# A change to a kernel

A Trainium2 kernel in raw Bass. Each change is traced through the code before it is run; then its result is given, and at the end why.

## The inputs

From the reference program:

~~~python
kernel_name = 'mk_xattn_ffn_d1_seqx_r4_08d96b'
~~~

The reference program's inputs, by name, type and shape:

~~~text
x: float32 [16, 256, 256]
ctx_1024: float32 [16, 256, 256]
L0_xattn_w_q: float32 [256, 256]
L0_xattn_w_k: float32 [256, 256]
L0_xattn_w_v: float32 [256, 256]
L0_xattn_w_o: float32 [256, 256]
L0_ffn_q_node_w: float32 [15, 256]
L0_ffn_q_node_b: float32 [15]
L0_ffn_q_w1: float32 [16, 256, 64]
L0_ffn_q_b1: float32 [16, 64]
L0_ffn_q_w2: float32 [16, 64, 256]
L0_ffn_q_b2: float32 [16, 256]
L0_ffn_k_node_w: float32 [15, 256]
L0_ffn_k_node_b: float32 [15]
L0_ffn_k_w1: float32 [16, 256, 64]
L0_ffn_k_b1: float32 [16, 64]
L0_ffn_k_w2: float32 [16, 64, 256]
L0_ffn_k_b2: float32 [16, 256]
L0_ffn_v_node_w: float32 [15, 256]
L0_ffn_v_node_b: float32 [15]
L0_ffn_v_w1: float32 [16, 256, 64]
L0_ffn_v_b1: float32 [16, 64]
L0_ffn_v_w2: float32 [16, 64, 256]
L0_ffn_v_b2: float32 [16, 256]
~~~

## The kernel

This version passes the check below. Parts that the changes do not touch are left out, as marked.

~~~python
from contextlib import ExitStack
import concourse.bass as bass
import numpy as np
from concourse import mybir
FP, BF, FR, I32 = mybir.dt.float32, mybir.dt.bfloat16, mybir.dt.float32r, mybir.dt.int32
ALU, ACT, AX = mybir.AluOpType, mybir.ActivationFunctionType, mybir.AxisListType
P = 128
NB, S, D = 16, 256, 256
T = S // P
C = D // P
NH = 16
DK = D // NH
HQ = 32 // DK
PARTS = 4
KS = PARTS * DK
TREES, LEAVES, NODES, HID = 3, 16, 15, 64
TL = TREES * LEAVES
RUN = P
NTOK = NB * S
BLOCKS = (NTOK - LEAVES) // RUN + LEAVES
BLOCKS += -BLOCKS % 8
ROWS = BLOCKS * RUN
EPS = 1e-5
WIDE = 3
Q_FACTOR = (2.0 ** 126, 2.0 ** 80, 2.0 ** 34), (2.0 ** -12, 2.0 ** -58, 2.0 ** -104)
K_FACTOR = (-2.0 ** -103, -2.0 ** -57, -2.0 ** -11), (-2.0 ** 35, -2.0 ** 81, -2.0 ** 127)
KN = KS + (P + WIDE - 1) // WIDE
KM = KN + 2
SC = DK ** -0.5
SC2 = D ** -0.5
PAIRS = NH // 2
STACKS = 4
QP, KP = 3, 2
UNLOADS = 16 * (QP + KP)
LAG = 3
RING = 3
SLOTS = 0, 1, 2, 4, 5, 6
NAL = 25
PIECES = 4
FIRST = 8
U = 4
UP = 8
KB = 13
XB = 8
QB = XB // 2
AHEAD = 2
TABLE2 = 3, 7
PAIRB = BLOCKS // 2
QUADB = BLOCKS // 4
W2, B1 = C * HID, C * HID + D
WROW = B1 + 1
def build(nc, x, ctxT, wqT, wkT, wvT, woT, nodeT, nodeb, leafw1, leafw2, out):
    ctx = ExitStack()
    scope = ExitStack()
    with ctx:
        def sb(name, shape, dt=FP, at=ctx):
            return at.enter_context(nc.sbuf_tensor(name, shape, dt))
        def sem(name):
            return ctx.enter_context(nc.semaphore(name))
        def sems(name, n=2):
            return [sem(f"{name}{i}") for i in range(n)]
        xs_dram = [nc.dram_tensor(f"xs_dram{t}", [ROWS, D], FP, kind="Internal").ap() for t in range(TREES)]
        parts_dram = [nc.dram_tensor(f"parts_dram{i}", [2, C, QP, P, S], FP, kind="Internal").ap() for i in range(2)]
        ys_dram = [nc.dram_tensor(f"ys_dram{t}", [ROWS, D], FP, kind="Internal").ap() for t in range(TREES)]
        x1_dram = nc.dram_tensor("x1_dram", [NTOK, D], FP, kind="Internal").ap()
        ident = sb("ident", [P, P])
# ... lines 67 to 71 left out
        wl0 = sb("wl0", [P, LEAVES, WROW])
# ... lines 73 to 78 left out
        smask, lidx, npg, npsum, first, moved, delta, dstep, inside0, inside1, owner, owned = (
            sb(n, [P, TL]) for n in ("smask", "lidx", "npg", "npsum", "first", "moved", "delta", "dstep",
                                     "inside0", "inside1", "owner", "owned"))
# ... lines 82 to 89 left out
        pairs = [ctx.enter_context(nc.psum_tensor(f"banks{i}", [P, 2, 512], FP)) for i in range(4)]
        banks = [pairs[i // 2][:, i % 2, :] for i in range(8)]
        def at(name, shape, dt=FP):
            return sb(name, shape, dt, scope)
# ... lines 94 to 124 left out
        g2 = at("g2", [P, T * TREES, NODES, 2])
        l2, l3 = at("l2", [P, T * TREES, 4]), at("l3", [P, T * TREES, 8])
        oh = [at(f"oh{i}", [P, T * TREES * LEAVES], BF) for i in range(2)]
        xn2s = [at(f"xn2s{i}", [P, T, D]) for i in range(RING)]
        b2raw, zero = at("b2raw", [P, TREES, D]), at("zero", [P, 3 * D])
        scope.close()
        tables = sb("tables", [P, 2 * LEAVES * WROW])
        wl = [wl0[:]] + [tables[:, t * LEAVES * WROW:(t + 1) * LEAVES * WROW].rearrange("p (l n) -> p l n", l=LEAVES)
                         for t in range(2)]
        wb1 = [sb(f"wb1{i}", [P, 2, W2]) for i in range(UP)]
        wb2 = [sb(f"wb2{i}", [P, WROW - W2]) for i in range(UP)]
        xb = [sb(f"xb{i}", [P, 4, D]) for i in range(QB)]
        xbT = [sb(f"xbT{i}", [P, C, 4, P]) for i in range(2)]
        hT = [sb(f"hT{i}", [P, 2, P]) for i in range(2)]
        yb = [sb(f"yb{i}", [P, 4, D]) for i in range(QB)]
        q_all, k_all = (sb(n, [P, NB, T * D]) for n in ("q_all", "k_all"))
        carved = [0]
        def carve(n, *shape):
            first = carved[0]
            carved[0] += n
            assert carved[0] <= 2 * LEAVES * WROW
            part = tables[:, first:first + n]
            return part.rearrange("p (t d) -> p t d", t=shape[0]) if shape else part
        vr = [carve(T * D, T) for _ in range(U)]
        qT, kT = ([carve(C * S) for _ in range(2)] for _ in "qk")
        pr = [carve(T * S, T) for _ in range(2)]
        prT = [carve(T * S, T) for _ in range(2)]
        m2, mb2, sum2, rsum2 = ([carve(T) for _ in range(2)] for _ in range(4))
# ... lines 153 to 177 left out
        (xbT_ps, xbT_sb, h_ps, h_sb, y_ps, y_sb, w_cp, b2_zero, b2_in, b2_hi, b2_lo, b2_sb, pmod_sb, sel_sb2) = (
            sem(n) for n in ("xbT_ps xbT_sb h_ps h_sb y_ps y_sb w_cp b2_zero b2_in b2_hi b2_lo b2_sb pmod_sb "
                             "sel_sb2").split())
        xb_in, y_out = sems("xb_in", QB), sems("y_out", QB)
        xb_first = sem("xb_first")
        q_in, k_in, k_late = sem("q_in"), sem("k_in"), sems("k_late", NB - KB)
# ... lines 184 to 188 left out
        def ge(eng, semaphore, value):
            if not isinstance(value, int) or value > 0:
                eng.wait_ge(semaphore, value)
        def apart(eng):
            eng.sem_inc(passed)
        def pipeline(step):
            for b in range(NB + 3):
                step(b, b // 2, b % 2)
        def zero_from(b):
            return 3 * (b + 2) if b <= 4 else 18 + 2 * (b - 4)
        def by_page(ap):
            return ap.rearrange("(s g) d -> s g d", g=BLOCKS)
        def al(m, k):
            return NAL * m + k
        def scattered(eng, tree, m):
            eng.wait_ge(scat[tree][m % RING], 16 * T * (m // RING + 1))
        def lag(b):
            return LAG + 1 if b < NB - 1 else LAG
        def st_banks(b, p):
            return S_BANKS if PAIRS * b + p >= PAIRS * (NB - 2) + 5 and p % 2 == 1 else ST_BANKS
        def has(b, k):
            return 0 <= b + k < NB
        def upto(b, k):
            return min(b + k + 1, NB)
        def ge_edge(eng, semaphore, b, k):
            ge(eng, semaphore, upto(b, k))
        NCONST = 3
        WARM, FILL, FILL_K, FILL_X = 36, 6, 24, 8
        IDLE = 14, 24, 30, 8, 16, 70, 24
        NALC = 11
        S_BANKS, ST_BANKS, W_BANKS, G6, G7 = pairs[0], pairs[1], banks[4:6], banks[6], banks[7]
        block = ctx.enter_context(nc.Block())
        @block.sync
        def _(sp):
            def load_x(b, s):
                ge(sp, xn_done, T * (b - 1))
                sp.dma_start(xt[s][:], x[bass.ds(b * S, S), :].rearrange("(t p) d -> p t d", p=P)).then_inc(x_in[s], 16)
            def load_c(b, s):
                ge(sp, v_ps, b - 1)
                sp.dma_start(ct[s][:], ctxT[bass.ds(b * D, D), :].rearrange("(c p) k -> p c k", p=P)).then_inc(c_in[s], 16)
            def load_xr(b, s):
                ge(sp, x1_sb, b - 1)
                sp.dma_start(xr[s][:], x[bass.ds(b * S, S), :].rearrange("(t p) d -> p t d", p=P)).then_inc(xr_in[s], 16)
            def landed(n):
                return 16 * STACKS * n
            def unload(b, n, s, m):
                hi, lo, hi_sem, lo_sem = ((q_hi, q_lo, qh_sb, ql_sb), (k_hi, k_lo, kh_sb, kl_sb))[m]
                if m == 0:
                    for r in range(4):
                        ge(sp, stacked[r][s], landed(n))
                sp.wait_ge(hi_sem, b + 1)
                sp.wait_ge(lo_sem, b + 1)
                for r, part in enumerate((hi, lo, hi) if m == 0 else (hi, lo)):
                    sp.dma_start(parts_dram[s][m, :, r].rearrange("c p k -> p c k"), part[s][:].bitcast(FP)).then_inc(unloaded[s], 16)
            def stack(b, s, r, ms=(0, 1)):
                ge(sp, st_ps, PAIRS * (b - 2) + 2 * r + 2)
                c, par = r // HQ, r % HQ
                hs = slice(4 * r, 4 * r + 4)
                for m, full in enumerate((q4, k4)):
                    src = parts_dram[s][m, c].rearrange("r (d e n) k -> e (r d) (n k)", e=HQ, n=4)[par]
                    if m in ms:
                        for x in range(2):
                            first = x * DK if m == 0 else 0
                            sp.dma_start(full[s][2 * DK * x:2 * DK * (x + 1), hs, :].bitcast(FP).rearrange("p h k -> p (h k)"),
                                         src[first:first + 2 * DK, :]).then_inc(stacked[r][s], 16)
            def zero_pages(b):
                k = 3 if b <= 3 else 2
                done = zeroed_first if b <= 3 else zeroed[b % 2]
                for tree in range(TREES):
                    sp.dma_start(by_page(xs_dram[tree])[:, zero_from(b):zero_from(b + 1), :],
                                 zero[:, 0:k * D].rearrange("p (r d) -> p r d", d=D)).then_inc(done, 16)
            def zero_after(b):
                sp.wait_ge(zeroed[b % 2], 16 * TREES * ((b - 4) // 2))
                zero_pages(b)
            def load_table(t, k):
                ls = slice(k * LEAVES // PIECES, (k + 1) * LEAVES // PIECES)
                sp.dma_start(wl[t][:, ls, 0:W2], leafw1[t, :, ls, :]).then_inc(wt_late[t], 16)
                for half in (0, HID):
                    sp.dma_start(wl[t][half:half + HID, ls, W2:WROW], leafw2[t, 0:HID, ls, :]).then_inc(wt_late[t], 16)
            def first_weights(k):
                ls = slice(k * LEAVES // FIRST, (k + 1) * LEAVES // FIRST)
                sp.dma_start(wl0[:, ls, 0:W2], leafw1[0, :, ls, :]).then_inc(wt_late[0], 16)
                for half in (0, HID):
                    sp.dma_start(wl0[half:half + HID, ls, W2:WROW], leafw2[0, 0:HID, ls, :]).then_inc(wt_late[0], 16)
                if k == 0:
                    sp.wait_ge(b2_zero, 1)
                    for row in range(0, P, 32):
                        sp.dma_start(b2raw[row:row + LEAVES, :, :],
                                     leafw2[:, HID, :, 0:D].rearrange("t l d -> l t d")).then_inc(b2_in, 16)
            def step(b, n, u):
                if b == NB - 1:
# ... lines 280 to 352 left out
            def quad_rows(ap, q):
                return by_page(ap)[:, 4 * q:4 * q + 4, :]
            def load_quad(q):
                ge(sp, xbT_ps, q - QB + 1)
                rows = quad_rows(xs_dram[q // QUADB], q % QUADB)
                if q == 0:
                    sp.dma_start(xb[0][:, 0:2, :], rows[:, 0:2, :]).then_inc(xb_first, 16)
                    sp.dma_start(xb[0][:, 2:4, :], rows[:, 2:4, :]).then_inc(xb_in[0], 16)
                else:
                    sp.dma_start(xb[q % QB][:], rows).then_inc(xb_in[q % QB], 16)
            def store_quad(q):
                sp.wait_ge(y_sb, q + 1)
                sp.dma_start(quad_rows(ys_dram[q // QUADB], q % QUADB), yb[q % QB][:]).then_inc(y_out[q % QB], 16)
            sp.wait_ge(zeroed[0], 16 * TREES * 8)
            sp.wait_ge(zeroed[1], 16 * TREES * 7)
# ... lines 368 to 382 left out
            def rows(ap, b):
                return ap[bass.ds(b * S, S), :].rearrange("(t p) d -> p t d", p=P)
            def load_x1r(i, u):
                b = i * U + u
                ge(sp, res_sb, T * (b - U + 1))
                sp.dma_start(x1r[u][:], rows(x1_dram, b)).then_inc(x1r_in[u], 16)
            def store_final(i, u):
                b = i * U + u
                sp.wait_ge(res_sb, T * (b + 1))
                sp.dma_start(rows(out, b), res[u][:]).then_inc(r_out[u], 16)
# ... lines 393 to 404 left out
        def _(pe):
            mm = nc.tensor.matmul
            def project(ps, w, actT):
                for o in range(C):
                    for c in range(C):
                        last = mm(ps[:, o * S:o * S + S], w[:, c, o * P:o * P + P], actT(c),
                                  start=(c == 0), stop=(c == C - 1))
                return last
            def scores(b, n, u, j):
                if j % 2 == 0:
                    pe.wait_ge(stacked[j // 2][1 - u], 16 * STACKS * (n + 1 + u))
                if j == 0 and b == 0:
                    pe.wait_ge(k_rows[1], 1)
                    pe.wait_ge(q_rows[1], 1)
                ge(pe, max_sb, PAIRS * (b + 1) + j)
                for e in range(2):
                    t, ps, q, k = 2 * j + e, S_BANKS[:, e, :], q4[1 - u], k4[1 - u]
                    mm(ps[:, 0:S], q[0:KN, t, P:S], k[0:KN, t, :], start=True, stop=True)
                    last = mm(ps[:, S:S + P], q[0:KN, t, 0:P], k[0:KN, t, 0:P], start=True, stop=True)
                last.then_inc(s_ps, 1)
            def scores_T(b, u, p):
                if p == 0:
                    pe.wait_ge(m_row, 32 * (b + 1))
                turn = PAIRS * b + p
                ge(pe, exp_sb, turn if turn < PAIRS * (NB - 2) + 5 else turn - 1)
                for e in range(2):
                    t, ps, q, k = 2 * p + e, st_banks(b, p)[:, e, :], q4[u], k4[u]
                    mm(ps[:, 0:S], k[0:KM, t, 0:P], q[0:KM, t, :], start=True, stop=True)
                    last = mm(ps[:, S:S + P], k[0:KM, t, P:S], q[0:KM, t, P:S], start=True, stop=True)
                last.then_inc(st_ps, 1)
# ... lines 435 to 449 left out
            def rows_of(b, par):
                pe.wait_ge(nd_sb, HQ * (b - 1) + par + 1)
                for t in range(T):
                    for c in range(C):
                        last = nc.tensor.transpose(W_BANKS[par][:, (t * C + c) * P:(t * C + c) * P + P],
                                                   nd[par][:, c * S + t * P:c * S + t * P + P], ident[:])
                last.then_inc(ndT_ps, 1)
            def rank(b, u):
                pe.wait_ge(oh_sb, b - 2)
                ge(pe, ml_sb, upto(b, 0))
                o = oh[1 - u]
                mm(G6[:, 128:128 + TL], trib[:], o[:, 0:TL], start=True, stop=True)
                mm(G6[:, 192:192 + TL], trib[:], o[:, TL:2 * TL], start=True, stop=False)
                mm(G6[:, 192:192 + TL], onesb[:], o[:, 0:TL], start=False, stop=True)
                mm(G6[:, 256:256 + TL], onesb[:], o[:, 0:TL], start=True, stop=False)
                mm(G6[:, 256:256 + TL], onesb[:], o[:, TL:2 * TL], start=False, stop=True
                   ).then_inc(rank_ps, 1)
            def maxima_T(b, u):
                pe.wait_ge(max_sb, PAIRS * (b + 1))
                ge(pe, xnT_sb, upto(b, 2))
                ge_edge(pe, sc_sb, b, -3)
                for t in range(T):
                    last = nc.tensor.transpose(G6[0:NH, t * P:t * P + P], mneg[u][:, t, :], ident[:])
                last.then_inc(mT_ps, 1)
            def warm(n):
                for _ in range(n):
                    mm(S_BANKS[:, 0, 0:P], onesb[:], onesb[:], start=True, stop=True)
# ... lines 477 to 592 left out
            def transpose_in(b):
                pe.wait_ge(xn_done, T * (b + 1))
                ge(pe, xnT_sb, b)
                for t in range(T):
                    for c in range(C):
                        last = nc.tensor.transpose(G6[:, c * S + t * P:c * S + t * P + P],
                                                   xn[b % 2][:, t, c * P:c * P + P], ident[:])
                last.then_inc(xnT_ps, 1)
# ... lines 601 to 637 left out
            pe.wait_ge(leafdiag_sb, TREES)
            pe.wait_ge(x1_sb, NB)
            mm(G7[:, 0:TREES * BLOCKS], onesb[:], leafdiag[:].rearrange("p r b -> p (r b)"),
               start=True, stop=True).then_inc(leaf_ps, 1)
            warm(IDLE[6])
            Q = TREES * QUADB
            def block_T(q):
                w = q % QB
                if q == 0:
                    pe.wait_ge(xb_first, 16)
                else:
                    pe.wait_ge(xb_in[w], 16 * (q // QB + 1))
                ge(pe, xbT_sb, q)
                for m in range(4):
                    if q == 0 and m == 2:
                        pe.wait_ge(xb_in[0], 16)
                    for c in range(C):
                        last = nc.tensor.transpose(banks[c][:, m * P:m * P + P], xb[w][:, m, c * P:c * P + P], ident[:])
                last.then_inc(xbT_ps, 1)
            def block_h(q):
                pe.wait_ge(xbT_sb, q + 1)
                pe.wait_ge(w_cp, 8 * (q + 1))
                ge(pe, h_sb, 2 * (q - 1))
                for r in range(2):
                    for c in range(C):
                        for e in range(2):
                            last = mm(banks[2 + q % 2][e * HID:(e + 1) * HID, r * P:r * P + P],
                                      wb1[(2 * q + r) % UP][:, e, c * HID:c * HID + HID], xbT[q % 2][:, c, 2 * e + r, :],
                                      start=(c == 0), stop=(c == C - 1))
                last.then_inc(h_ps, 1)
            def block_out(q):
                pe.wait_ge(h_sb, 2 * (q + 1))
                ge(pe, y_sb, q - 1)
                if q == 0:
                    pe.wait_ge(b2_sb, 2 * TREES)
                    pe.wait_ge(sel_sb2, 1)
                for r in range(2):
                    for e in range(2):
                        half = slice(e * HID, (e + 1) * HID)
                        mm(pairs[2 + q % 2][:, e, r * D:r * D + D], hT[q % 2][half, r, :],
                           wb2[(2 * q + r) % UP][half, 0:D], start=True, stop=False)
                    for e in range(2):
                        half, page = slice(e * HID, (e + 1) * HID), 4 * q + 2 * e + r
                        last = mm(pairs[2 + q % 2][:, e, r * D:r * D + D], sel[half, page:page + 1].to_broadcast([HID, P]),
                                  b2t[half, q // QUADB, :], start=False, stop=True)
                last.then_inc(y_ps, 1)
            block_T(0)
            block_T(1)
            block_h(0)
            for q in range(Q):
                if q + 2 < Q:
                    block_T(q + 2)
                if q + 1 < Q:
                    block_h(q + 1)
                block_out(q)
            pe.wait_ge(y_sb, Q)
            def transposes(i, u):
                b = i * U + u
                if b == 0:
                    pe.wait_ge(q_in, 16 * NB * T)
                    pe.wait_ge(k_in, 16 * KB * T)
                if b >= KB:
                    pe.wait_ge(k_late[b - KB], 16 * T)
                for ps, src, done, free in ((banks[0], q_all, tq_ps, qT_sb), (banks[1], k_all, tk_ps, kT_sb)):
                    ge(pe, free, b)
                    for t in range(T):
                        for c in range(C):
                            last = nc.tensor.transpose(ps[:, c * S + t * P:c * S + t * P + P],
                                                       src[:, b, t * D + c * P:t * D + c * P + P], ident[:])
                    last.then_inc(done, 1)
            def scores(i, u):
                b, w = i * U + u, u % 2
                pe.wait_ge(qT_sb, b + 1)
                pe.wait_ge(kT_sb, b + 1)
                ge(pe, e2_sb, T * (b - 1))
                for t in range(T):
                    for c in range(C):
                        last = mm(banks[2 + w][:, t * S:t * S + S], qT[w][:, c * S + t * P:c * S + t * P + P],
                                  kT[w][:, c * S:c * S + S], start=(c == 0), stop=(c == C - 1))
                last.then_inc(s2_ps, 1)
            def probs_T(i, u):
                b, w = i * U + u, u % 2
                pe.wait_ge(e2_sb, T * (b + 1))
                ge(pe, pT_sb, b - 1)
                for qt in range(T):
                    for kt in range(T):
                        last = nc.tensor.transpose(banks[4 + w][:, kt * S + qt * P:kt * S + qt * P + P],
                                                   pr[w][:, qt, kt * P:kt * P + P], ident[:])
                last.then_inc(pT_ps, 1)
            def values(i, u):
                b, w = i * U + u, u % 2
                pe.wait_ge(pT_sb, b + 1)
                pe.wait_ge(v_in[u], 32 * (i + 1))
                ge(pe, res_sb, T * (b - 1))
                for t in range(T):
                    for kt in range(T):
                        last = mm(banks[6 + w][:, t * D:t * D + D], prT[w][:, kt, t * P:t * P + P], vr[u][:, kt, :],
                                  start=(kt == 0), stop=(kt == T - 1))
                last.then_inc(o_ps, 1)
            def finals(i, more):
                for u in range(U):
                    if u + 2 < U or more:
                        transposes(i + (u + 2) // U, (u + 2) % U)
                    probs_T(i, u)
                    if u + 1 < U or more:
                        scores(i + (u + 1) // U, (u + 1) % U)
                    values(i, u)
# ... lines 745 to 752 left out
        def _(act):
            def exps(b, p):
                act.wait_ge(st_ps, PAIRS * b + p + 1)
                if p % 2 == 0:
                    ge(act, pv_ps, 4 * (b - 1) + p // 2 + 1)
                nc.scalar.activation(pt[:, 2 * p:2 * p + 2, :], st_banks(b, p)[:, :, 0:S + P], ACT.Exp,
                                     scale=SC).then_inc(exp_sb, 1)
            def weighed(b, par):
                act.wait_ge(pv_ps, 4 * (b - 1) + 3 + par)
                ge(act, ndT_ps, HQ * (b - 2) + par + 1)
                nc.scalar.copy(nd[par][:], W_BANKS[par][:]).then_inc(nd_sb, 1)
            def step(b, n, u):
                for j in range(PAIRS):
                    if j == 0 and has(b, -1) and b < NB:
                        exps(b - 1, 4)
                    if j == 0 and has(b, 2):
                        act.wait_ge(xnT_ps, b + 3)
                        ge(act, q_ps, b + 2)
                        nc.scalar.copy(xnT[:], G6[:]).then_inc(xnT_sb, 1)
                    if j == 2 and has(b, 2):
                        act.wait_ge(q_ps, b + 3)
                        ge(act, unloaded[u], UNLOADS * (n + 1))
                        nc.scalar.copy(q_hi[u][:].rearrange("p c k -> p (c k)"), G7[:]).then_inc(qh_sb, 1)
                    if j == 3 and has(b, -1):
                        weighed(b, 0)
                    if j == 7 and has(b, -1):
                        act.wait_ge(aT_ps, b)
                        ge(act, wo_ps, b - 1)
                        nc.scalar.copy(aT[:], W_BANKS[1][:]).then_inc(aT_sb, 1)
                    if j == 4 and has(b, 2):
                        act.wait_ge(k_ps, b + 3)
                        nc.scalar.copy(k_hi[u][:].rearrange("p c k -> p (c k)"), G7[:]).then_inc(kh_sb, 1)
                    if j == 5 and has(b, -1):
                        weighed(b, 1)
                    if j == 5 and has(b, -2):
                        act.wait_ge(xn2T_ps, b - 1)
                        ge(act, node_ps, b - 2)
                        nc.scalar.copy(xn2T[:], G6[:]).then_inc(xn2T_sb, 1)
                    if j == 6 and has(b, 1):
                        act.wait_ge(v_ps, b + 2)
# ... lines 793 to 809 left out
            for dst, src, landed in ((wk, wkT, wk_in), (wq, wqT, wq_in), (wv, wvT, weights), (wo, woT, weights)):
                act.dma_start(dst[:], src.rearrange("(c p) n -> p c n", p=P)).then_inc(landed, 16)
            act.dma_start(ndT[:], nodeT.rearrange("(c p) n -> p c n", p=P)).then_inc(weights, 16)
            for t in range(T):
                act.dma_start(ndb[:, t, :], nodeb.to_broadcast([P, TREES * NODES])).then_inc(weights, 16)
            def high(part, ps, ready, count, done):
                act.wait_ge(ready, count)
                nc.scalar.copy(part[:].rearrange("p c k -> p (c k)"), ps[:]).then_inc(done, 1)
            def ramp():
                act.wait_ge(k_factor, 8)
# ... lines 820 to 822 left out
                act.wait_ge(xnT_ps, 1)
                nc.scalar.copy(xnT[:], G6[:]).then_inc(xnT_sb, 1)
                high(q_hi[0], G7, q_ps, 1, qh_sb)
                high(k_hi[1], W_BANKS[1], k_ps, 2, kh_sb)
                act.wait_ge(xnT_ps, 2)
                nc.scalar.copy(xnT[:], G6[:]).then_inc(xnT_sb, 1)
                high(q_hi[1], G7, q_ps, 2, qh_sb)
                act.wait_ge(vp_ones, 2)
                act.wait_ge(v_ps, 1)
                nc.scalar.copy(vp[0][:].rearrange("p t h c -> p (t h) c")[:, :, 0:DK],
                               G7[:].rearrange("p (m c) -> p m c", c=DK)).then_inc(v_sb, 1)
            ramp()
            pipeline(step)
            def copy_xT(q):
                act.wait_ge(xbT_ps, q + 1)
                ge(act, h_ps, q - 1)
                nc.scalar.copy(xbT[q % 2][:].rearrange("p c m k -> p c (m k)"), pairs[0][:]).then_inc(xbT_sb, 1)
            def relu(q):
                act.wait_ge(h_ps, q + 1)
                ge(act, y_ps, q - 1)
                for r in range(2):
                    nc.scalar.activation(hT[q % 2][:, r, :], banks[2 + q % 2][:, r * P:r * P + P], ACT.Relu,
                                         bias=wb2[(2 * q + r) % UP][:, D:D + 1]).then_inc(h_sb, 1)
            def copy_y(q):
                act.wait_ge(y_ps, q + 1)
                ge(act, y_out[q % QB], 16 * (q // QB))
                nc.scalar.copy(yb[q % QB][:].rearrange("p (e r) d -> p e (r d)", e=2), pairs[2 + q % 2][:]).then_inc(y_sb, 1)
            Q = TREES * QUADB
            copy_xT(0)
            copy_xT(1)
            relu(0)
            for q in range(Q):
                if q + 2 < Q:
                    copy_xT(q + 2)
                if q + 1 < Q:
                    relu(q + 1)
                copy_y(q)
            def copy_qT(i, u):
                b = i * U + u
                act.wait_ge(tq_ps, b + 1)
                ge(act, s2_ps, b - 1)
                nc.scalar.copy(qT[u % 2][:], banks[0][:]).then_inc(qT_sb, 1)
            def exps(i, u):
                b, w = i * U + u, u % 2
                act.wait_ge(mb2_sb, b + 1)
                ge(act, pT_ps, b - 1)
                ge(act, rs2_sb, b - 1)
                for t in range(T):
                    nc.scalar.activation(pr[w][:, t, :], banks[2 + w][:, t * S:t * S + S], ACT.Exp, scale=SC2,
                                         bias=mb2[w][:, t:t + 1], accum_out=sum2[w][:, t:t + 1]).then_inc(e2_sb, 1)
            def finals(i, more):
                for u in range(U):
                    if u + 2 < U or more:
                        copy_qT(i + (u + 2) // U, (u + 2) % U)
                    if u + 1 < U or more:
                        exps(i + (u + 1) // U, (u + 1) % U)
# ... lines 879 to 886 left out
        def _(v):
            def norm_in(b, n, s):
                v.wait_ge(x_in[s], 16 * (n + 1))
                for t in range(T):
                    nc.vector.bn_stats(st1[:, t, :], xt[s][:, t, :]).then_inc(stats1, 1)
                v.wait_ge(stats1, T * (b + 1))
                ge(v, rstd1, b)
                apart(v)
                for t in range(T):
                    nc.vector.bn_aggr(mv1[:, t, :], st1[:, t, :]).then_inc(aggr1, 1)
            def norm_out(b, s):
                v.wait_ge(rstd1, b + 1)
                ge(v, xnT_ps, b - 1)
                for t in range(T):
                    nc.vector.tensor_scalar(xn[s][:, t, :], xt[s][:, t, :], mv1[:, t, 0:1], rs1[:, t:t + 1],
                                            ALU.subtract, ALU.mult).then_inc(xn_done, 1)
            def divide(b, par):
                v.wait_ge(ndT_ps, HQ * (b - 1) + par + 1)
                heads = W_BANKS[par][:].rearrange("p (m c) -> p m c", c=32)
                nc.vector.reciprocal(rden[par][:], heads[:, :, DK]).then_inc(rden_sb, 1)
                v.wait_ge(rden_sb, HQ * (b - 1) + par + 1)
                ge(v, aT_ps, b - 1)
                nc.vector.tensor_tensor(arow[:].rearrange("p t (c e g k) -> p (t c) e g k", c=C, e=HQ, g=4)[:, :, par],
                                        heads.rearrange("p (x g) c -> p x g c", g=4)[:, :, :, 0:DK],
                                        rden[par][:].rearrange("p (x g) -> p x g", g=4).unsqueeze(3).to_broadcast(
                                            [P, T * C, 4, DK]),
                                        ALU.mult).then_inc(a_sb, 1)
            def low_part(b, u, hi, lo, hi_sem, lo_sem):
                v.wait_ge(hi_sem, b + 3)
                nc.vector.tensor_tensor(lo[u][:].rearrange("p c k -> p (c k)"), G7[:],
                                        hi[u][:].bitcast(FP).rearrange("p c k -> p (c k)"),
                                        ALU.subtract).then_inc(lo_sem, 1)
            def residual(b, n, u):
                v.wait_ge(wo_ps, b - 1)
                v.wait_ge(xr_in[u], 16 * n)
                ge(v, x1_out[u], 16 * (n - 1))
                ge(v, xn2_sb, T * (b - 2))
                nc.vector.tensor_tensor(x1[u][:].rearrange("p t d -> p (t d)"), G7[:],
                                        xr[u][:].rearrange("p t d -> p (t d)"), ALU.add).then_inc(x1_sb, 1)
            def max_rows(b):
                v.wait_ge(mT_ps, b + 1)
                ge(v, m_row, 32 * b)
                nc.vector.tensor_copy(m_hi[0:NH, :], G6[0:NH, 0:S]).then_inc(mh_sb, 1)
                v.wait_ge(mh_sb, b + 1)
                nc.vector.tensor_tensor(m_lo[0:NH, :], G6[0:NH, 0:S], m_hi[0:NH, :].bitcast(FP), ALU.subtract).then_inc(ml_sb, 1)
            def residual_stats(b, u):
                v.wait_ge(x1_sb, b - 1)
                for t in range(T):
                    nc.vector.bn_stats(st2[:, t, :], x1[u][:, t, :]).then_inc(stats2, 1)
                v.wait_ge(stats2, T * (b - 1))
                ge(v, rstd2, b - 2)
                apart(v)
                for t in range(T):
                    nc.vector.bn_aggr(mv2[:, t, :], st2[:, t, :]).then_inc(aggr2, 1)
# ... lines 941 to 994 left out
            def output_bias(t):
                if t == 0:
                    v.wait_ge(b2_in, 16 * 4)
                    v.wait_ge(v_ps, NB)
                    nc.vector.tensor_scalar(pmod_i[:], pgno_i[:], 5, None, ALU.logical_shift_right).then_inc(pmod_sb, 1)
                    v.wait_ge(pmod_sb, 1)
                    nc.vector.scalar_tensor_tensor(pmod[:], pmod_i[:], -32.0, pgno[:], ALU.mult, ALU.add).then_inc(pmod_sb, 1)
# ... lines 1002 to 1008 left out
            def tree(b, n, u):
# ... lines 1010 to 1013 left out
                scr = sc[:].rearrange("p t (r m) -> p (t r) m", m=NODES)
                nc.vector.tensor_scalar(g2[:, :, :, 1], scr, 0.0, None, ALU.is_ge).then_inc(g_step, 1)
                nc.vector.tensor_scalar(g2[:, :, :, 0], scr, 0.0, None, ALU.is_lt).then_inc(g_step, 1)
                v.wait_ge(g_step, 2 * (b - 1))
                R = T * TREES
                src = g2[:, :, 0, :]
                for lvl, (dst, done) in enumerate(((l2[:], lvl2), (l3[:], lvl3),
# ... lines 1021 to 1026 left out
                    nc.vector.tensor_tensor(dst.rearrange("p r (m e) -> p r m e", e=2),
                                            src.unsqueeze(3).to_broadcast([P, R, m, 2]),
                                            g2[:, :, m - 1:2 * m - 1, :], ALU.mult).then_inc(done, 1)
                    if done is not oh_sb:
                        v.wait_ge(done, b - 1)
                    src = dst
            def allocate(m, j):
                s = m % 2
                tt, ts, stt = nc.vector.tensor_tensor, nc.vector.tensor_scalar, nc.vector.scalar_tensor_tensor
                def by_half(tile):
                    return tile[:].unsqueeze(1).to_broadcast([P, T, TL])
# ... lines 1038 to 1095 left out
            def low(hi, lo, ps, hi_sem, count, lo_sem):
                v.wait_ge(hi_sem, count)
                nc.vector.tensor_tensor(lo[:].rearrange("p c k -> p (c k)"), ps[:],
                                        hi[:].bitcast(FP).rearrange("p c k -> p (c k)"), ALU.subtract).then_inc(lo_sem, 1)
            def first_maxima(j):
                v.wait_ge(s_ps, j + 1)
                two = ST_BANKS if j % 2 else S_BANKS
                for t, cols in ((1, slice(0, S)), (0, slice(S, S + P))):
                    last = nc.vector.tensor_reduce(mneg[0][:, t, 2 * j:2 * j + 2], two[:, :, cols],
                                                   axis=AX.X, op=ALU.max, negate=True)
                last.then_inc(max_sb, 1)
# ... lines 1107 to 1137 left out
            v.wait_ge(pmod_sb, 2)
            nc.vector.tensor_scalar(sel[:], G7[:, 0:TREES * BLOCKS], pmod[:, 0:1], None, ALU.is_equal).then_inc(sel_sb2, 1)
            v.wait_ge(leaves, 1)
            def take_weights(tree, i, u):
                q, r = u // 2, u % 2
                if u == 0:
                    v.load(leaf_of, blockleaf[0:1, bass.ds(2 * XB * i, 2 * XB)])
                if r == 0:
                    ge(v, y_ps, i * QB + q - UP // 2 + 1)
                for e in range(2):
                    half, page = slice(e * HID, (e + 1) * HID), 4 * q + 2 * e + r
                    leaf = v.snap(leaf_of[page], min_val=0, max_val=LEAVES - 1)
                    here = wl[tree][:, bass.ds(leaf, 1), :].rearrange("p o n -> p (o n)")
                    nc.vector.tensor_copy(wb1[u % UP][:, e, :], here[:, 0:W2]).then_inc(w_cp, 1)
                    nc.vector.tensor_copy(wb2[u % UP][half, :], here[half, W2:WROW]).then_inc(w_cp, 1)
            leaf_of = [v.alloc_register(f"leaf_of{n}") for n in range(2 * XB)]
            K = PAIRB // XB
            for tree in range(TREES):
                v.wait_ge(wt_late[tree], 48 * (FIRST if tree == 0 else PIECES))
                for u in range(XB):
                    take_weights(tree, tree * K, u)
# ... lines 1159 to 1161 left out
            def copy_kT(i, u):
                b = i * U + u
                v.wait_ge(tk_ps, b + 1)
                ge(v, s2_ps, b - 1)
                nc.vector.tensor_copy(kT[u % 2][:], banks[1][:]).then_inc(kT_sb, 1)
            def maxima(i, u):
                b, w = i * U + u, u % 2
                v.wait_ge(s2_ps, b + 1)
                nc.vector.tensor_reduce(m2[w][:], banks[2 + w][:].rearrange("p (t k) -> p t k", t=T), axis=AX.X,
                                        op=ALU.max, negate=True).then_inc(m2_sb, 1)
                v.wait_ge(m2_sb, b + 1)
                ge(v, e2_sb, T * (b - 1))
                nc.vector.tensor_scalar(mb2[w][:], m2[w][:], SC2, None, ALU.mult).then_inc(mb2_sb, 1)
            def copy_pT(i, u):
                b, w = i * U + u, u % 2
                v.wait_ge(pT_ps, b + 1)
                ge(v, o_ps, b - 1)
                nc.vector.tensor_copy(prT[w][:].rearrange("p t k -> p (t k)"), banks[4 + w][:]).then_inc(pT_sb, 1)
                nc.vector.reciprocal(rsum2[w][:], sum2[w][:]).then_inc(rs2_sb, 1)
            def finish(i, u):
                b, w = i * U + u, u % 2
                v.wait_ge(rs2_sb, b + 1)
                v.wait_ge(o_ps, b + 1)
                v.wait_ge(x1r_in[u], 16 * (i + 1))
                ge(v, r_out[u], 16 * i)
                for t in range(T):
                    nc.vector.scalar_tensor_tensor(res[u][:, t, :], banks[6 + w][:, t * D:t * D + D],
                                                   rsum2[w][:, t:t + 1], x1r[u][:, t, :],
                                                   ALU.mult, ALU.add).then_inc(res_sb, 1)
            def finals(i, more):
                for u in range(U):
                    if u + 2 < U or more:
                        copy_kT(i + (u + 2) // U, (u + 2) % U)
                    copy_pT(i, u)
                    if u + 1 < U or more:
                        maxima(i + (u + 1) // U, (u + 1) % U)
                    finish(i, u)
# ... lines 1199 to 1206 left out
        def _(gp):
            pool = nc.gpsimd
            pool.memset(ident[:], 0.0).then_inc(ident_ok, 1)
            pool.memset(onesb[:], 1.0).then_inc(ones_ok, 1)
            pool.memset(mhalf[:], -0.5).then_inc(ident_ok, 1)
# ... lines 1212 to 1215 left out
            def half(ap, h):
                return ap[:, h * P:h * P + P]
# ... lines 1218 to 1233 left out
            def factors_q():
                pool.memset(qw, 0.0).then_inc(q_factor, 1)
                for i in range(WIDE):
                    gp.wait_ge(q_factor, 1 + 2 * i)
                    for h in range(T):
                        pool.affine_select(out=half(qw, h), in_=half(qw, h), compare_op=ALU.not_equal, fill=Q_FACTOR[h][i],
                                           base=WIDE * KS - i, pattern=[[1, P]], channel_multiplier=-WIDE
                                           ).then_inc(q_factor, 1)
            factors_k()
            def late_consts():
                for tile, value in ((cnt[0], 0.0), (pages[0], 0), (ends[0], 0.0), (shift[0], 0.0), (owner, 0.0), (smask, 1.0)):
                    pool.memset(tile[:], value).then_inc(alloc_const, 1)
                pool.iota(pgno_i[:], pattern=[[0, 1]], base=0, channel_multiplier=1).then_inc(alloc_const, 1)
                pool.iota(lidx_i[:], pattern=[[0, TREES], [1, LEAVES]], base=0, channel_multiplier=0).then_inc(alloc_const, 1)
                gp.wait_ge(alloc_const, 8)
                pool.memset(smask[:].rearrange("p (r l) -> p r l", l=LEAVES)[:, :, 0:1], 0.0).then_inc(alloc_const, 1)
                pool.tensor_copy(pgno[:], pgno_i[:]).then_inc(alloc_const, 1)
                pool.tensor_copy(lidx[:], lidx_i[:]).then_inc(alloc_const, 1)
                gp.wait_ge(alloc_const, 11)
                pool.memset(b2raw[:], 0.0).then_inc(b2_zero, 1)
                gp.wait_ge(b2_zero, 1)
            def rsqrt(b, aggr, mv, ve, var_sem, rs, rstd_sem, prev_read):
                gp.wait_ge(aggr, T * (b + 1))
                ge(gp, *prev_read)
                apart(gp)
                pool.tensor_scalar(ve[:], mv[:, :, 1], EPS, None, ALU.add).then_inc(var_sem, 1)
                gp.wait_ge(var_sem, b + 1)
                pool.tensor_tensor(rs[:], ve[:], mhalf[:], ALU.pow).then_inc(rstd_sem, 1)
            def scatter(m, tree, ts=range(T)):
                if m == 0:
                    gp.wait_ge(zeroed_first, 16 * TREES * 6)
                else:
                    gp.wait_ge(zeroed[(m + 3) % 2], 16 * TREES * ((m + 1) // 2))
                gp.wait_ge(alloc, al(m, NAL))
                for t in ts:
                    k = (m * T + t) * TREES + tree
                    gp.indirect_dma_start(xs_dram[tree], bass.IndirectOffsetOnAxis(ap=place[:, k:k + 1], axis=0),
                                          xn2s[m % RING][:, t, :], None).then_inc(scat[tree][m % RING], 16)
            def step(b, n, u):
                for j in range(PAIRS):
                    if j in SLOTS and has(b, -4) and b < NB - 1:
                        gp.wait_ge(exp_sb, PAIRS * (b - 1) + j + (LAG + 2 if j < LAG else LAG + 1))
                        scatter(b - 4, SLOTS.index(j) // T, (SLOTS.index(j) % T,))
                    if j == 1 and has(b, -2):
# ... lines 1278 to 1288 left out
            LAST_SCATTERS = (((NB - 4, 2), (NB - 3, 0)),
# ... lines 1290 to 1307 left out
                gp.wait_ge(k_factor, 8)
                pool.tensor_copy(k4[1][KS:P, :, :], kf.unsqueeze(1).to_broadcast([P - KS, NH, S])
                                 ).then_inc(k_rows[1], 1)
                pool.tensor_copy(q4[1][KS:P, :, :], qf.unsqueeze(1).to_broadcast([P - KS, NH, S])
                                 ).then_inc(q_rows[1], 1)
                gp.wait_ge(k_rows[1], 1)
                gp.wait_ge(q_rows[1], 1)
                late_consts()
            ramp()
            pipeline(step)
            for s in range(2):
                gp.wait_ge(x1_out[s], 16 * (NB // 2))
            def gather_row(tree, t, rows_all, done):
                m = t * TREES + tree
                gp.indirect_dma_start(rows_all[:, t // T, (t % T) * D:(t % T) * D + D], None, ys_dram[tree],
                                      bass.IndirectOffsetOnAxis(ap=place[:, m:m + 1], axis=0)).then_inc(done, 16)
            for tree, rows_all, done, count in ((0, q_all, q_in, NB * T), (1, k_all, k_in, KB * T)):
                for s in range(QB):
                    gp.wait_ge(y_out[s], 16 * (tree + 1) * QUADB // QB)
                for t in range(count):
                    gp.wait_ge(y_ps, (tree + 1) * QUADB + t * (QUADB - 2) // count)
                    gather_row(tree, t, rows_all, done)
            for s in range(QB):
                gp.wait_ge(y_out[s], 16 * TREES * QUADB // QB)
            def gather(i, u):
                b = i * U + u
                ge(gp, o_ps, b - U + 1)
                gp.wait_ge(tq_ps, b + 1)
                ge(gp, v_in[u], 32 * i)
                for t in range(T):
                    m = (b * T + t) * TREES + TREES - 1
                    gp.indirect_dma_start(vr[u][:, t, :], None, ys_dram[TREES - 1],
                                          bass.IndirectOffsetOnAxis(ap=place[:, m:m + 1], axis=0)
                                          ).then_inc(v_in[u], 16)
            for i in range(NB // U):
                for u in range(U):
                    gather(i, u)
                    b = i * U + u - U
                    if 0 <= b < NB - KB:
                        for t in range(T):
                            gather_row(1, (KB + b) * T + t, k_all, k_late[b])
def kernel(**a):
    import concourse.bacc as bacc
    from concourse.bass_utils import run_bass_kernel_spmd as run
    a = {k: np.asarray(v) for k, v in a.items()}
    n = {k: a[f"L0_xattn_{k}"] for k in ("w_q", "w_k", "w_v", "w_o")}
    f = {k: np.stack([a[f"L0_ffn_{t}_{k}"] for t in "qkv"]) for k in ("node_w", "node_b", "w1", "b1", "w2", "b2")}
    leafw1 = f["w1"].reshape(TREES, LEAVES, C, P, HID).transpose(0, 3, 1, 2, 4).reshape(TREES, P, LEAVES, C * HID)
    leafw2 = np.zeros((TREES, HID + 1, LEAVES, D + 1), np.float32)
    leafw2[:, 0:HID, :, 0:D] = f["w2"].transpose(0, 2, 1, 3)
    leafw2[:, HID, :, 0:D] = f["b2"]
    leafw2[:, 0:HID, :, D] = f["b1"].transpose(0, 2, 1)
    def by_dim(w):
        return w.reshape(D, C, NH // C, DK).transpose(0, 1, 3, 2).reshape(D, D)
    arrays = {
        "x": a["x"].reshape(NTOK, D),
        "ctxT": a["ctx_1024"].transpose(0, 2, 1).reshape(NB * D, S),
        "wqT": by_dim(n["w_q"].T), "wkT": by_dim(n["w_k"].T), "wvT": n["w_v"].T, "woT": n["w_o"].T,
        "nodeT": f["node_w"].reshape(TREES * NODES, D).T,
        "nodeb": f["node_b"].reshape(1, TREES * NODES),
        "leafw1": leafw1, "leafw2": leafw2,
    }
    arrays = {k: np.ascontiguousarray(v) for k, v in arrays.items()}
    nc = bacc.Bacc("TRN2", target_bir_lowering=False, num_devices=1)
    args = {k: nc.dram_tensor(k, v.shape, mybir.dt.from_np(v.dtype), kind="ExternalInput").ap()
            for k, v in arrays.items()}
    out = nc.dram_tensor("out", (NTOK, D), FP, kind="ExternalOutput").ap()
    build(nc, **args, out=out)
    r = run(nc, [arrays], core_ids=[0])
    return r.results[0]["out"].reshape(NB, S, D)
~~~

## The check

Each version is built for the chip and then run in the instruction-level simulator with its race detector on. The run must end, and the outputs must be finite and agree with the reference within bounds. A version can fail by a data race, a semaphore race, a deadlock, NaN or inf, wrong values, a read of memory that it has not written, or a refusal by the build. The simulator fills memory that was never written with NaN and refuses most reads of bytes that still belong to an earlier tile. The race detector takes semaphore waits and drains, with what follows from them, as order. Queue order serves between TensorE's matmuls and transposes, except in the row-tile case below; on another engine it does not order a compute instruction's write after an earlier compute instruction's read, whatever the distance. It also counts as data races, when nothing orders them, two engines on one PSUM bank and 32-partition quadrant, reads included; two matmuls from different row tiles of one tiling mode into one bank and quadrant; and two Pool instructions in which different Q7 cores both read or both write the same 16 partitions, the cores being counted from each operand's start partition. A wait on an engine's compute instruction covers its earlier compute instructions. Most reads of SBUF or PSUM bytes last written under another tensor's name are refused, padding included.

## Change 1, to the kernel above

~~~diff
--- before.py
+++ after.py
@@ -43,6 +43,8 @@
 KB = 13
 XB = 8
 QB = XB // 2
+XT = 4
+Q_IN_WL0 = 12
 AHEAD = 2
 TABLE2 = 3, 7
 PAIRB = BLOCKS // 2
@@ -134,10 +136,16 @@
         wb1 = [sb(f"wb1{i}", [P, 2, W2]) for i in range(UP)]
         wb2 = [sb(f"wb2{i}", [P, WROW - W2]) for i in range(UP)]
         xb = [sb(f"xb{i}", [P, 4, D]) for i in range(QB)]
-        xbT = [sb(f"xbT{i}", [P, C, 4, P]) for i in range(2)]
+        xbT = [sb(f"xbT{i}", [P, 4, C, P]) for i in range(XT)]
         hT = [sb(f"hT{i}", [P, 2, P]) for i in range(2)]
         yb = [sb(f"yb{i}", [P, 4, D]) for i in range(QB)]
-        q_all, k_all = (sb(n, [P, NB, T * D]) for n in ("q_all", "k_all"))
+        k_all = sb("k_all", [P, NB, T * D])
+        q_rest = sb("q_rest", [P, NB - Q_IN_WL0, T * D])
+        wl0_flat = wl0[:].rearrange("p l n -> p (l n)")
+        def q_rows_of(b):
+            return wl0_flat[:, b * T * D:(b + 1) * T * D] if b < Q_IN_WL0 else q_rest[:, b - Q_IN_WL0, :]
+        def k_rows_of(b):
+            return k_all[:, b, :]
         carved = [0]
         def carve(n, *shape):
             first = carved[0]
@@ -217,6 +225,7 @@
         IDLE = 14, 24, 30, 8, 16, 70, 24
         NALC = 11
         S_BANKS, ST_BANKS, W_BANKS, G6, G7 = pairs[0], pairs[1], banks[4:6], banks[6], banks[7]
+        H_BANK = banks[3]
         block = ctx.enter_context(nc.Block())
         @block.sync
         def _(sp):
@@ -647,22 +656,27 @@
                     pe.wait_ge(xb_first, 16)
                 else:
                     pe.wait_ge(xb_in[w], 16 * (q // QB + 1))
-                ge(pe, xbT_sb, q)
+                ge(pe, xbT_sb, q - 1)
                 for m in range(4):
                     if q == 0 and m == 2:
                         pe.wait_ge(xb_in[0], 16)
+                    if q % 2 == 1 and m == 2:
+                        ge(pe, h_sb, 4 if q == 3 else 2 * (q - 3))
                     for c in range(C):
-                        last = nc.tensor.transpose(banks[c][:, m * P:m * P + P], xb[w][:, m, c * P:c * P + P], ident[:])
+                        first = (m % 2) * D + c * P
+                        last = nc.tensor.transpose(pairs[q % 2][:, m // 2, first:first + P], xb[w][:, m, c * P:c * P + P],
+                                                   ident[:])
                 last.then_inc(xbT_ps, 1)
             def block_h(q):
-                pe.wait_ge(xbT_sb, q + 1)
+                pe.wait_ge(xbT_sb, 2 if q < 2 else min(q - q % 2 + 4, Q))
                 pe.wait_ge(w_cp, 8 * (q + 1))
                 ge(pe, h_sb, 2 * (q - 1))
                 for r in range(2):
+                    first = (q % 2) * D + r * P
                     for c in range(C):
                         for e in range(2):
-                            last = mm(banks[2 + q % 2][e * HID:(e + 1) * HID, r * P:r * P + P],
-                                      wb1[(2 * q + r) % UP][:, e, c * HID:c * HID + HID], xbT[q % 2][:, c, 2 * e + r, :],
+                            last = mm(H_BANK[e * HID:(e + 1) * HID, first:first + P],
+                                      wb1[(2 * q + r) % UP][:, e, c * HID:c * HID + HID], xbT[q % XT][:, 2 * e + r, c, :],
                                       start=(c == 0), stop=(c == C - 1))
                 last.then_inc(h_ps, 1)
             def block_out(q):
@@ -681,15 +695,17 @@
                         last = mm(pairs[2 + q % 2][:, e, r * D:r * D + D], sel[half, page:page + 1].to_broadcast([HID, P]),
                                   b2t[half, q // QUADB, :], start=False, stop=True)
                 last.then_inc(y_ps, 1)
-            block_T(0)
-            block_T(1)
-            block_h(0)
-            for q in range(Q):
-                if q + 2 < Q:
-                    block_T(q + 2)
-                if q + 1 < Q:
-                    block_h(q + 1)
-                block_out(q)
+            def both(part, first):
+                for q in (first, first + 1):
+                    if q < Q:
+                        part(q)
+            both(block_T, 0)
+            both(block_h, 0)
+            both(block_T, 2)
+            for q in range(0, Q, 2):
+                both(block_T, q + 4)
+                both(block_out, q)
+                both(block_h, q + 2)
             pe.wait_ge(y_sb, Q)
             def transposes(i, u):
                 b = i * U + u
@@ -698,12 +714,12 @@
                     pe.wait_ge(k_in, 16 * KB * T)
                 if b >= KB:
                     pe.wait_ge(k_late[b - KB], 16 * T)
-                for ps, src, done, free in ((banks[0], q_all, tq_ps, qT_sb), (banks[1], k_all, tk_ps, kT_sb)):
+                for ps, src, done, free in ((banks[0], q_rows_of(b), tq_ps, qT_sb), (banks[1], k_rows_of(b), tk_ps, kT_sb)):
                     ge(pe, free, b)
                     for t in range(T):
                         for c in range(C):
                             last = nc.tensor.transpose(ps[:, c * S + t * P:c * S + t * P + P],
-                                                       src[:, b, t * D + c * P:t * D + c * P + P], ident[:])
+                                                       src[:, t * D + c * P:t * D + c * P + P], ident[:])
                     last.then_inc(done, 1)
             def scores(i, u):
                 b, w = i * U + u, u % 2
@@ -835,28 +851,31 @@
             pipeline(step)
             def copy_xT(q):
                 act.wait_ge(xbT_ps, q + 1)
-                ge(act, h_ps, q - 1)
-                nc.scalar.copy(xbT[q % 2][:].rearrange("p c m k -> p c (m k)"), pairs[0][:]).then_inc(xbT_sb, 1)
+                ge(act, h_ps, q - XT + 1)
+                nc.scalar.copy(xbT[q % XT][:].rearrange("p (a m) c k -> p a (m c k)", a=2), pairs[q % 2][:]).then_inc(xbT_sb, 1)
             def relu(q):
                 act.wait_ge(h_ps, q + 1)
                 ge(act, y_ps, q - 1)
                 for r in range(2):
-                    nc.scalar.activation(hT[q % 2][:, r, :], banks[2 + q % 2][:, r * P:r * P + P], ACT.Relu,
+                    first = (q % 2) * D + r * P
+                    nc.scalar.activation(hT[q % 2][:, r, :], H_BANK[:, first:first + P], ACT.Relu,
                                          bias=wb2[(2 * q + r) % UP][:, D:D + 1]).then_inc(h_sb, 1)
             def copy_y(q):
                 act.wait_ge(y_ps, q + 1)
                 ge(act, y_out[q % QB], 16 * (q // QB))
                 nc.scalar.copy(yb[q % QB][:].rearrange("p (e r) d -> p e (r d)", e=2), pairs[2 + q % 2][:]).then_inc(y_sb, 1)
             Q = TREES * QUADB
-            copy_xT(0)
-            copy_xT(1)
-            relu(0)
-            for q in range(Q):
-                if q + 2 < Q:
-                    copy_xT(q + 2)
-                if q + 1 < Q:
-                    relu(q + 1)
-                copy_y(q)
+            def both(part, first):
+                for q in (first, first + 1):
+                    if q < Q:
+                        part(q)
+            both(copy_xT, 0)
+            both(relu, 0)
+            both(copy_xT, 2)
+            for q in range(0, Q, 2):
+                both(copy_xT, q + 4)
+                both(copy_y, q)
+                both(relu, q + 2)
             def copy_qT(i, u):
                 b = i * U + u
                 act.wait_ge(tq_ps, b + 1)
@@ -1317,16 +1336,16 @@
             pipeline(step)
             for s in range(2):
                 gp.wait_ge(x1_out[s], 16 * (NB // 2))
-            def gather_row(tree, t, rows_all, done):
+            def gather_row(tree, t, rows_of_batch, done):
                 m = t * TREES + tree
-                gp.indirect_dma_start(rows_all[:, t // T, (t % T) * D:(t % T) * D + D], None, ys_dram[tree],
+                gp.indirect_dma_start(rows_of_batch(t // T)[:, (t % T) * D:(t % T) * D + D], None, ys_dram[tree],
                                       bass.IndirectOffsetOnAxis(ap=place[:, m:m + 1], axis=0)).then_inc(done, 16)
-            for tree, rows_all, done, count in ((0, q_all, q_in, NB * T), (1, k_all, k_in, KB * T)):
+            for tree, rows_of_batch, done, count in ((0, q_rows_of, q_in, NB * T), (1, k_rows_of, k_in, KB * T)):
                 for s in range(QB):
                     gp.wait_ge(y_out[s], 16 * (tree + 1) * QUADB // QB)
                 for t in range(count):
                     gp.wait_ge(y_ps, (tree + 1) * QUADB + t * (QUADB - 2) // count)
-                    gather_row(tree, t, rows_all, done)
+                    gather_row(tree, t, rows_of_batch, done)
             for s in range(QB):
                 gp.wait_ge(y_out[s], 16 * TREES * QUADB // QB)
             def gather(i, u):
@@ -1345,7 +1364,7 @@
                     b = i * U + u - U
                     if 0 <= b < NB - KB:
                         for t in range(T):
-                            gather_row(1, (KB + b) * T + t, k_all, k_late[b])
+                            gather_row(1, (KB + b) * T + t, k_rows_of, k_late[b])
 def kernel(**a):
     import concourse.bacc as bacc
     from concourse.bass_utils import run_bass_kernel_spmd as run
~~~

### Trace

1. The hunks, in order.
- Constants: `XT = 4`, `Q_IN_WL0 = 12`.
- Allocation: `xbT` goes from 2 to 4 buffers, laid out `[P, 4, C, P]`. `q_all` is replaced by `wl0_flat` (batches 0 to 11) and `q_rest` (12 to 15).
- `H_BANK = banks[3]`.
- `block_T`: writes `pairs[q % 2]`, waits `xbT_sb` at `q - 1`, gains an `h_sb` wait on odd q. `block_h`: new `xbT_sb` count, writes `H_BANK` from column `(q % 2) * D + r * P`.
- TensorE order: quads go two at a time through `both`.
- `transposes`: the sources are `q_rows_of(b)` and `k_rows_of(b)`.
- ScalarE: `copy_xT` reads `pairs[q % 2]` and waits `h_ps` at `q - 3`; `relu` reads `H_BANK`; paired order.
- Pool: `gather_row` takes a function, in the tree loop.
- Pool: the late gather uses `k_rows_of`.

2. Numbers. `BLOCKS` is 4080 // 128 + 16 = 47, rounded to 48. So `QUADB` = 12, Q = 36, `QB` = 4, `WROW` = 128 + 256 + 1 = 385. `pairs[0]` is banks 0 and 1; `pairs[1]` is banks 2 and 3. Odd quads therefore transpose m = 2, 3 into bank 3, which is also `H_BANK`.

3. Space and bounds. `xbT` grows by 2 × 4 KiB per partition. `q_all` (32 KiB) becomes `q_rest` (8 KiB). The net change is 16 KiB less. `wl0_flat` holds 16 × 385 = 6160 floats and batch 11 ends at 12 × 512 = 6144, inside the row. `hT`, `yb` and `k_all` move to other bytes freed by `scope.close()`; those allocations are left out, so that overlap cannot be traced.

4. Program orders, with T, h, o for `block_T`, `block_h`, `block_out` and c, r, y for `copy_xT`, `relu`, `copy_y`.
TensorE: T0 T1 h0 h1 T2 T3, then T4 T5 o0 o1 h2 h3, then T6 T7 o2 o3 h4 h5, and so on.
ScalarE: c0 c1 r0 r1 c2 c3, then c4 c5 y0 y1 r2 r3, then c6 c7 y2 y3 r4 r5.

5. Layout. T(q) puts block (m, c) in bank m // 2 of the pair, at column (m % 2) × 256 + c × 128. The copy's destination `"p (a m) c k -> p a (m c k)"` with a = 2 is [P, 2, 512] in the same order. `block_h` reads `xbT[q % XT][:, 2 * e + r, c, :]`, row block then c. The indices agree.

6. Can T(q) overwrite a pair that ScalarE still copies? The previous copy out of `pairs[q % 2]` is c(q − 2), whose increment makes `xbT_sb` = q − 1. `ge(pe, xbT_sb, q - 1)` asks for that: T2 waits 1, T3 waits 2, T35 waits 34. That line closes it.

7. Can c(q) overwrite an `xbT` slot that TensorE still reads? The previous reader is h(q − 4), which makes `h_ps` = q − 3. `ge(act, h_ps, q - XT + 1)` gives 1 for c4 and 32 for c35, the exact counts.

8. Bank 3, odd transposes against `relu` reads. T3 follows h1 and waits `h_sb` ≥ 4 before m = 2, which is r0 and r1 at two increments each. T5 waits 2 × 2 = 4, and the last h issued before it is still h1. T7 follows h3 and waits 8, which is r3. T35 follows h31 and waits 64, which is r31. The m = 0, 1 blocks land in bank 2, which `relu` no longer reads. Each odd transpose is ordered after the reads.

9. Bank 3, h writes against the copies out of `pairs[1]`. h0 and h1 wait `xbT_sb` ≥ 2, so c1 is done. h2 and h3 wait min(6, 36) = 6, so c5 is done. h34 waits min(38, 36) = 36. An even h from h2 on also sits behind the earlier `relu` calls: `xbT_sb` ≥ 8 for h4 names c7, and a wait on c7 covers r2 and r3, issued before it on ScalarE. No conflict here.

10. Bank 3, h(q + 1) against r(q) for even q. Before the change these used `banks[2 + q % 2]`, two banks; now both use `H_BANK`. Is r0 ordered against h1?
h0 writes columns 0:256 and ends with `last.then_inc(h_ps, 1)`.
r0 waits `act.wait_ge(h_ps, q + 1)`, which is 1, and `ge(act, y_ps, q - 1)`, which is −1 and skipped. It then reads `H_BANK[:, 0:128]` and `H_BANK[:, 128:256]` on all 128 partitions.
h1 follows h0 on TensorE. Its waits are `xbT_sb` ≥ 2, `w_cp` ≥ 16 and `ge(pe, h_sb, 2 * (q - 1))`, which is 0 and skipped. It writes columns 256:512, with e = 0 on partitions 0 to 63 and e = 1 on 64 to 127, so all four quadrants.
`xbT_sb` ≥ 2 names c1, which precedes r0 on ScalarE and says nothing of r0. `w_cp` ≥ 16 names copies of `take_weights` with i = 0, q = 1, whose `y_ps` wait is 0 + 1 − 4 + 1 = −2 and skipped, so no path from r0 reaches them. In the other direction r0 never waits for `h_ps` ≥ 2.
The columns are disjoint, but the Trainium skill, PSUM — Partial Sum Buffer, states that two engines on one bank and quadrant collide even at different addresses, and that the guard must go by bank and quadrant. The check counts this as a data race. The ScalarE reads of r0 and the TensorE writes of h1 share bank 3 with no order either way.

11. Later trips. h3 waits `h_sb` ≥ 4 (r1) and `xbT_sb` ≥ 6, while r2 waits `h_ps` ≥ 3 and `y_ps` ≥ 1. h35 waits `h_sb` ≥ 68 (r33), while r34 waits `h_ps` ≥ 35. The same gap recurs in all 18 pairs.

12. Does a hang come earlier? T0, T1 and h0 need `xb_first`, `xb_in[0]`, `xb_in[1]`, `xbT_sb` ≥ 2 and `w_cp` ≥ 8; c0 and c1 need only `xbT_ps` 1 and 2. h1 adds `w_cp` ≥ 16, reachable without `y_ps` (step 10). Further on, o2 needs `h_sb` ≥ 6 from r2, which follows y1 and h2, both reachable. h5 needs `w_cp` ≥ 48, whose copies wait `y_ps` ≥ 2, and o3 precedes h5. T5 now comes before o0 and needs the load of quad 5; the loop that orders `load_quad` and `store_quad` is left out. Any stall there would come after h1 and r0.

13. The gathers into `wl0`. They overwrite tree 0's weights, read by VectorE in 12 × 8 = 96 copies. The first gather waits `y_ps` ≥ 12, which is o11. That waits `h_sb` ≥ 24 (r11), which waits `h_ps` ≥ 12 (h11), which waits `w_cp` ≥ 96. The write follows the reads. `wl0_flat` is a view of `wl0`, so the name is the same, and `transposes` reads it after `q_in` ≥ 16 × 32, all 32 gathers, those into `q_rest` included.

14. Accumulation. In `block_h` each (r, e) group opens with `start=(c == 0)`; the e groups use different quadrants, and each r group closes before the next start. Sharing the bank changes no sum.

15. Weighing. The printed lines give no ground for a refusal by the build. The fault certain on every schedule is step 10: r0 and h1 on bank 3, unordered, in the first pair of the leaf phase. The possible stall of step 12 would be met later, and the moved SBUF addresses of step 3 are untraced. The forecast is a data race reported as a PSUM bank conflict between `relu(0)` and `block_h(1)`.

Verdict before the run: it fails with a data race (chance of passing: 4 in 100).

### Result

The version failed with a data race.

~~~text
PsumBankConflict: PSUM bank conflict (core 0): Activation READ(banks1) and the earlier PE WRITE(banks1) both use PSUM bank 3, partitions 0-31, and nothing orders them: the earlier instruction is PE instruction #2586 and engine Activation is only synchronized with PE instructions through #2579.
Prior Instruction I-4585 :  PE Matmult out=[dt.float32@banks1_set+896:[[1024, 64], [1, 128]]] in=[dt.float32@xbT1_set+384:[[1024, 128], [1, 128]], dt.float32@wb13_set+64:[[256, 128], [1, 64]]] start_tensor_calc=False stop_tensor_calc=True tile_size=(128, 64) tile_position=(0, 0) 
Current Instruction I-6923 : ACT Activation wait:S[h_ps]>=1 out=[dt.float32@hT0_set:[[256, 128], [1, 128]]] in=[dt.float32@banks1_set+512:[[1024, 128], [1, 128]], dt.float32@wb20_set+256:[[257, 128], [1, 1]], 1, 0] func=ActivationFunctionType.Relu  update:S[h_sb]++1
~~~

## Trying a fix

Step 10 found this fault. In the message the earlier PE write, I-4585 at `banks1` offset 896, is the last matmul of h1 on partitions 0-31; the Activation read at offset 512 is r0, whose `h_ps` ≥ 1 covers PE only through #2579, short of #2586.

~~~diff
--- before.py
+++ after.py
@@ -855,5 +855,5 @@
                 nc.scalar.copy(xbT[q % XT][:].rearrange("p (a m) c k -> p a (m c k)", a=2), pairs[q % 2][:]).then_inc(xbT_sb, 1)
             def relu(q):
-                act.wait_ge(h_ps, q + 1)
+                act.wait_ge(h_ps, q - q % 2 + 2)
                 ge(act, y_ps, q - 1)
                 for r in range(2):
~~~

Each `relu` now waits for both `block_h` calls of its pair: r0 for 2, r34 for 36, which is Q. An odd `block_h` waits only for the preceding pair's `relu`, so no cycle arises. The following `block_h` pair sits behind `block_out`, which waits for both `relu` calls. What remains is the left-out load and store order, where T5 before o0 could stall, and the moved SBUF addresses. Chance of passing: 77 in 100.

The patched version passed the check.

The run confirms that the new wait removes the conflict and that no stall follows in the simulator; the patched version was not run on a chip. This cures the fault and gives up the overlap of an even `relu` with its pair's odd `block_h`. An odd `block_h` could instead wait `ge(pe, h_sb, 2 * q)`, which gives up the same overlap; that form was not run. "waits only for the preceding pair's `relu`" is false: h1 waits for none, and each odd `block_h` also waits `xbT_sb` and `w_cp`. The run shows that no cycle arises all the same.

## Why change 1 failed

The deciding rule is in the Trainium skill, PSUM — Partial Sum Buffer: two engines may not use one bank and 32-partition quadrant together, even at disjoint columns. Before the change `banks[2 + q % 2]` put neighbouring quads in different banks, so `relu`'s wait on its own quad's product, with the `h_sb` wait in `block_h`, was enough.

A chip would be harmed whenever the two overlap in time: that page reports `PSUM_COLLISION`, status 1004, and mostly wrong data for the colliding reader.

The trace in hindsight. Step 10 decided it, and step 11 rightly extended it to all 18 pairs; the message names the first pair alone, and the repair covers them all.

Step 3 (reuse of freed SBUF bytes) and step 12 (the order of `load_quad` and `store_quad`) rested on left-out lines. The patched version differs from the failing one in the `relu` wait alone and passes, so neither doubt is a fault in the simulator.

To carry over. When two alternating PSUM buffers are folded into column halves of one bank, recheck each wait by bank and quadrant: wherever two engines share a quadrant, an access to one half must be ordered against the other engine's accesses to the other half, reads included, and a reader's wait on its own producer is not enough.
